# A change to a kernel

A Trainium2 kernel in Tile for eight cores. Each change is traced through the code before it is run; then its result is given, and at the end why.

## The inputs

From the reference program:

~~~python
kernel_name = 'mk_conv_seq_d2_conv_nchw96_r4_8a7427'
~~~

The reference program's inputs, by name, type and shape, before any split over the cores:

~~~text
x: bfloat16 [32, 24, 56, 56]
L0_conv_conv_w: bfloat16 [24, 1, 7, 7]
L0_conv_conv_b: bfloat16 [24]
L0_conv_ln_g: bfloat16 [24]
L0_conv_ln_b: bfloat16 [24]
L0_conv_w1: bfloat16 [24, 96]
L0_conv_b1: bfloat16 [96]
L0_conv_w2: bfloat16 [96, 24]
L0_conv_b2: bfloat16 [24]
L0_conv_layer_scale: bfloat16 [24, 1, 1]
L1_conv_fc1_w: bfloat16 [24, 24]
L1_conv_fc1_b: bfloat16 [24]
L1_conv_fc1_s: bfloat16 [24]
L1_conv_fc1_t: bfloat16 [24]
L1_conv_ew: bfloat16 [48, 48]
L1_conv_eb: bfloat16 [48]
L1_conv_es: bfloat16 [48]
L1_conv_et: bfloat16 [48]
L1_conv_fc2_w: bfloat16 [24, 48]
L1_conv_fc2_b: bfloat16 [24]
L1_conv_fc2_s: bfloat16 [24]
L1_conv_fc2_t: bfloat16 [24]
~~~

## The kernel

This version passes the check below. Parts that the changes do not touch are left out, as marked.

~~~python
import contextlib
import ml_dtypes
import numpy as np
import concourse.bass as bass
from concourse import mybir
BF = mybir.dt.bfloat16
F16 = mybir.dt.float16
F32 = mybir.dt.float32
ACT = mybir.ActivationFunctionType
OP = mybir.AluOpType
EN = mybir.EngineType
AX = mybir.AxisListType
PSUM = bass.MemoryType.PSUM
BIG = 30000.0
NPOS = 7
CH = 448
NT = 7
def input_shard_spec():
    return {"x": (("core_a", "core_b", "hbm"), None, None, None)}
def _tables():
    p = np.arange(128)
    ident = np.eye(128, dtype=np.float32)
# ... lines 23 to 25 left out
    same = (p[:, None] // 64) == (p[None, :] // 64)
# ... lines 27 to 37 left out
    blk = np.zeros((128, 4), np.float32)
# ... lines 39 to 45 left out
def kernel(tc, ins, outs):
# ... lines 47 to 53 left out
    with contextlib.ExitStack() as es_:
        const = es_.enter_context(tc.tile_pool(name="const", bufs=1))
        lnst = contextlib.ExitStack()
        ln = lnst.enter_context(tc.tile_pool(name="ln", bufs=1))
        mst = es_.enter_context(tc.manual_schedule(engines={EN.PE, EN.Activation, EN.DVE, EN.Pool, EN.SP}))
        cw = ln.tile([2, 12, 49], BF, name="cw")
        nc.sync.dma_start(out=cw[:].rearrange("a c k -> a (c k)"),
                          in_=ins["L0_conv_conv_w"][:, :, :, :].rearrange("(a c) o x y -> a (c o x y)", a=2))
        cbias = const.tile([1, 24], BF, name="cbias")
        nc.gpsimd.dma_start(out=cbias[:], in_=ins["L0_conv_conv_b"][:].unsqueeze(0))
        xs = ln.tile([128, 12, 4, 62], BF, name="xs")
# ... lines 65 to 67 left out
        qz = ln.tile([2, 2752], F32, name="qz")
# ... lines 69 to 72 left out
        ones = const.tile([128, 128], BF, name="ones")
        nc.vector.memset(ones[:], 1.0)
        ones1 = ones[0:1, :]
        T = ln.tile([128, 12 * 448], BF, name="T")
        def load_xs(c0, c1, engs):
            for b in range(4):
                for cg in range(2):
                    engs[cg].dma_start(out=xs[64 * cg : 64 * cg + 56, c0:c1, b, 3:59],
                                  in_=x[b, 12 * cg + c0 : 12 * cg + c1, :, :].rearrange("c h w -> h c w"))
        def load_T(c0, c1):
            n = 448 * (c1 - c0)
            src = qrow[0:2, 5 + 448 * c0 : 5 + 448 * c0 + n]
            nc.sync.dma_start(out=T[:, 448 * c0 : 448 * c0 + n],
                              in_=bass.AP(src.tensor, src.offset, [[src.ap[0][0], 2], [1, 64], [1, n]]))
# ... lines 87 to 91 left out
        for c0, c1 in ((0, 2), (2, 4), (4, 8), (8, 12)):
            load_T(c0, c1)
        cb = const.tile([128, 576], BF, name="cb")
        ident = cb[:, 0:128]
# ... lines 96 to 99 left out
        vn = const.tile([24, 10], BF, name="vn")
        names = ["L0_conv_ln_g", "L0_conv_ln_b", "L1_conv_fc1_s", "L1_conv_fc1_b", "L1_conv_fc1_t",
                 "L1_conv_fc2_s", "L1_conv_fc2_b", "L1_conv_fc2_t", "L0_conv_layer_scale", "L0_conv_b2"]
        def load_v(i, eng):
            a = ins[names[i]]
            a = a[:, :, :].rearrange("c a b -> c (a b)") if names[i] == "L0_conv_layer_scale" else a[:].unsqueeze(1)
            eng.dma_start(out=vn[:, i : i + 1], in_=a)
        w1n = const.tile([25, 96], BF, name="w1n")
        w2n = const.tile([96, 24], BF, name="w2n")
        fc1n = const.tile([24, 24], BF, name="fc1n")
        cf = const.tile([128, 134], F32, name="cf")
# ... lines 111 to 118 left out
        nc.scalar.dma_start(out=w1n[0:24, :], in_=ins["L0_conv_w1"][:, :])
        nc.scalar.dma_start(out=w1n[24:25, :], in_=ins["L0_conv_b1"][:].unsqueeze(0))
        nc.sync.dma_start(out=cb[:], in_=cb_d[:, :])
        nc.sync.dma_start(out=cf[:], in_=cf_d[:, :])
        xc = const.tile([128, 3136], BF, name="xc")
# ... lines 124 to 126 left out
        ewn = const.tile([48, 48], BF, name="ewn")
        nc.sync.dma_start(out=ewn[:], in_=ins["L1_conv_ew"][:, :])
        fc2n = const.tile([24, 48], BF, name="fc2n")
        nc.sync.dma_start(out=fc2n[:], in_=ins["L1_conv_fc2_w"][:, :])
        on = const.tile([48, 3], BF, name="on")
        for i, n in enumerate(["L1_conv_eb", "L1_conv_es", "L1_conv_et"]):
            nc.sync.dma_start(out=on[:, i : i + 1], in_=ins[n][:].unsqueeze(1))
        zT = const.tile([128, 2, 14, 2, 56], F16, name="zT")
        epsv = const.tile([128, 1], F32, name="epsv")
        nc.vector.memset(epsv[:], 1e-5)
        def ztile(name, shape, dt, dst=None):
            t_ = const.tile(shape, dt, name=name)
            nc.gpsimd.memset(t_[:], 0.0)
            return t_
        halfm = const.tile([128, 16], F32, name="halfm")
        nc.gpsimd.memset(halfm[:], -0.5)
        w1p = ztile("w1p", [128, 4, 96], BF)
        rep25 = ztile("rep25", [25, 4, 32], BF)
        f1r = ztile("f1r", [24, 4, 32], BF)
        f1bd = ztile("f1bd", [128, 128], BF)
        f1T = ztile("f1T", [24, 4, 32], F32)
        er = ztile("er", [48, 3, 32], BF)
        WA = ztile("WA", [128, 2, 64], BF)
        WS = ztile("WS", [128, 2, 64], BF)
        WB = ztile("WB", [128, 2, 48], BF)
        f2r = ztile("f2r", [24, 128], BF)
        fc2p = ztile("fc2p", [112, 2, 128], BF)
        z = const.tile([128, 2, 56, 32], F16, name="z")
        nc.gpsimd.memset(z[:, :, :, 24:32], 0.0)
        identh = const.tile([128, 128], F16, name="identh")
        blk4b = const.tile([128, 4], BF, name="blk4b")
        nc.gpsimd.tensor_copy(out=blk4b[:], in_=blk4)
        blk4h = blk4b[:]
        nc.gpsimd.tensor_copy(out=identh[:], in_=flip)
        nc.gpsimd.tensor_copy(out=rep25[:, :, 0:25], in_=ident[0:25, 0:25].unsqueeze(1).broadcast_to([25, 4, 25]))
        nc.gpsimd.tensor_copy(out=f1r[:, :, 0:24], in_=fc1n[:].unsqueeze(1).broadcast_to([24, 4, 24]))
        V = const.tile([128, 10], F32, name="V")
        lng, lnb, f1s, f1b, f1t, f2s, f2b, f2t, lsv, b2v = [V[:, i : i + 1] for i in range(10)]
        lnbp = const.tile([128, 1], F32, name="lnbp")
        w2Tl = const.tile([24, 96], F32, name="w2Tl")
        F2h = const.tile([96, 24], F16, name="F2h")
        F2l = const.tile([96, 24], BF, name="F2l")
        vb = const.tile([128, 1], F32, name="vb")
        ybias = const.tile([128, 1], F32, name="ybias")
        obias = const.tile([128, 1], F32, name="obias")
        w2l = const.tile([96, 24], BF, name="w2l")
        def acopy(o, i, **kw):
            nc.scalar.activation(out=o, in_=i, func=ACT.Copy, **kw)
        def prep_v(pw):
            nc.tensor.matmul(pw[:, 0:10], lhsT=rep[0:24, :], rhs=vn[:], start=True, stop=True)
            acopy(V[:], pw[:, 0:10])
            nc.gpsimd.tensor_tensor(out=lnbp[:], in0=lnb, in1=pad1, op=OP.add)
            nc.gpsimd.tensor_tensor(out=vb[:], in0=lsv, in1=b2v, op=OP.mult)
        def prep_w1(pw):
            nc.tensor.matmul(pw[:, 0:96], lhsT=rep25[:].rearrange("p a b -> p (a b)"), rhs=w1n[:], start=True, stop=True)
            for b in range(4):
                acopy(w1p[32 * b : 32 * b + 32, b, :], pw[32 * b : 32 * b + 32, 0:96])
        def prep_w2(pw):
            nc.tensor.matmul(pw[0:24, 0:96], lhsT=w2n[:], rhs=ident[0:96, 0:96], start=True, stop=True)
            nc.scalar.activation(out=w2Tl[:], in_=pw[0:24, 0:96], func=ACT.Identity, scale=lsv[0:24, :])
        def prep_fc1(pw):
            nc.tensor.matmul(pw[:, 0:24], lhsT=f1r[:].rearrange("p a b -> p (a b)"), rhs=ident[0:24, 0:24], start=True, stop=True)
            for b in range(4):
                acopy(f1bd[32 * b : 32 * b + 32, 32 * b : 32 * b + 24], pw[32 * b : 32 * b + 32, 0:24])
            acopy(f1T[:, :, 0:24], pw[0:24, 0:24].unsqueeze(1).broadcast_to([24, 4, 24]))
        def prep_F2(pw):
            nc.tensor.matmul(pw[0:96, 0:24], lhsT=w2Tl[:], rhs=f1T[:, 0, 0:24], start=True, stop=True)
            nc.vector.tensor_copy(out=F2h[:], in_=pw[0:96, 0:24])
            nc.vector.tensor_tensor(out=F2l[:], in0=pw[0:96, 0:24], in1=F2h[:], op=OP.subtract)
        def prep_yb(pw):
            nc.tensor.matmul(pw[:, 0:1], lhsT=f1T[:].rearrange("p a b -> p (a b)"), rhs=vb[0:24, :], start=True, stop=True)
            nc.vector.tensor_tensor(out=ybias[:], in0=pw[:, 0:1], in1=f1b, op=OP.add)
            nc.vector.tensor_scalar(out=ybias[:], in0=ybias[:], scalar1=f1s, scalar2=f1t, op0=OP.mult, op1=OP.add)
            nc.vector.tensor_tensor(out=ybias[:], in0=ybias[:], in1=pad2, op=OP.add)
        def flip_back(ip, wq, pz):
            n = 4 if wq < 3 else 2
            for k in range(n):
                wb = wq * 4 + k
                nc.tensor.matmul(pz[:, k, :], lhsT=z[:, ip, 4 * wb : 4 * wb + 4, :].rearrange("p a b -> p (a b)"), rhs=identh[:], start=True, stop=True)
            zo = zT[:, ip, wq * 4 : wq * 4 + n]
            zi = pz[:, 0:n, :].rearrange("p k (f h) -> p k f h", f=2)[:, :, :, 0:56]
            if ip == 0 or wq % 2 == 0:
                nc.scalar.activation(out=zo, in_=zi, func=ACT.Identity, scale=lng, bias=lnbp[:])
            else:
                nc.vector.tensor_scalar(out=zo, in0=zi, scalar1=lng, scalar2=lnbp[:], op0=OP.mult, op1=OP.add)
        with tc.tile_pool(name="ps1", bufs=1, space=PSUM) as ps1, \
             tc.tile_pool(name="psw", bufs=1, space=PSUM) as psw, \
             lnst:
            cps = [ps1.tile([128, 512], F32, name=f"cp{k}", tag=f"cp{k}") for k in range(4)]
            cp45 = ps1.tile([128, 2, 512], F32, name="cp45", tag="cp45")
            cps += [cp45[:, 0, :], cp45[:, 1, :]]
            stat = psw.tile([128, 512], F32, name="stat", tag="st")
            pw = psw.tile([128, 512], F32, name="pw", tag="pw")
            def warm(n):
                for _ in range(n):
                    nc.tensor.matmul(pw[:].rearrange("p (a b) -> p a b", a=4), lhsT=ones[:], rhs=ones[:].unsqueeze(1).broadcast_to([128, 4, 128]),
                                     start=True, stop=True)
            warm(9)
            sq0 = const.tile([1, 1], F32, name="sq0")
            nc.scalar.activation(out=sq0[:], in_=ones[0:1, 0:1], func=ACT.Sqrt)
            psum_ = ln.tile([128, 6, 112], F32, name="psum_")
            sq = [[ln.tile([128, 4, 56], BF, name=f"sq{ip}_{k}") for k in range(6)] for ip in range(2)]
            zc = [ln.tile([128, 4, 56], F32, name=f"zc{k}") for k in range(6)]
# ... lines 230 to 256 left out
            def bank(bk, ip):
                return cps[bk][:, 0:448].rearrange("p (c n) -> p c n", c=4)[:, :, 56 * ip : 56 * ip + 56]
            def center0(bk):
                nc.vector.scalar_tensor_tensor(out=zc[bk][:], in0=psum_[:, 0, 0:56].unsqueeze(1).broadcast_to([128, 4, 56]),
                                               scalar=-1.0 / 24, in1=bank(bk, 0), op0=OP.mult, op1=OP.add)
                nc.scalar.activation(out=sq[0][bk][:], in_=zc[bk][:], func=ACT.Square)
            def center1(bk):
                for m in (mh, ml):
                    nc.tensor.matmul(bank(bk, 1), lhsT=ident, rhs=m[:].unsqueeze(1).broadcast_to([128, 4, 56]),
                                     start=False, stop=(m is ml), skip_group_check=True)
            def square1(bk):
                nc.scalar.activation(out=sq[1][bk][:], in_=bank(bk, 1), func=ACT.Square)
            def squares(bk, ip):
                for c4 in range(4):
                    nc.tensor.matmul(svar[ip], lhsT=ident, rhs=sq[ip][bk][:, c4, :], start=(bk == 0 and c4 == 0),
                                     stop=(bk == 5 and c4 == 3), skip_group_check=True)
            def rstd(ip):
                nc.scalar.activation(out=rs[:, 56 * ip : 56 * ip + 56], in_=svar[ip], func=ACT.Sqrt, bias=epsv[:], scale=1.0 / 24)
            def scale(ip):
                r = rs[:, 56 * ip : 56 * ip + 56]
                nc.vector.reciprocal(out=r, in_=r)
                for bk in range(6):
                    c0 = 12 * (bk % 2) + 4 * (bk // 2)
                    nc.vector.tensor_tensor(
                        out=z[:, ip, :, c0 : c0 + 4].rearrange("p n c -> p c n"),
                        in0=zc[bk][:] if ip == 0 else bank(bk, 1),
                        in1=r.unsqueeze(1).broadcast_to([128, 4, 56]), op=OP.mult)
            for i in range(3):
                conv(i)
            for f, pt in ((prep_v, stat), (prep_fc1, pw), (prep_w2, stat), (prep_w1, pw)):
                f(pt)
            mh = ln.tile([128, 56], BF, name="mh")
            ml = ln.tile([128, 56], BF, name="ml")
            rs = ln.tile([128, 112], F32, name="rs")
            nc.vector.tensor_scalar(out=mh[:], in0=psum_[:, 0, 56:112], scalar1=-1.0 / 24, scalar2=None, op0=OP.mult)
            nc.vector.scalar_tensor_tensor(out=ml[:], in0=psum_[:, 0, 56:112], scalar=-1.0 / 24, in1=mh[:], op0=OP.mult, op1=OP.subtract)
            for bk in range(6):
                center0(bk)
# ... lines 295 to 305 left out
            rstd(1)
            nc.scalar.activation(out=sq0[:], in_=rs[0:1, 56:57], func=ACT.Gelu)
            scale(1)
            for wq in range(4):
                flip_back(0, wq, psw.tile([128, 4, 128], F32, name="pz", tag=("st", "pw")[wq % 2]))
        on32 = const.tile([48, 4], F32, name="on32")
        dw = const.tile([48, 24], F32, name="dw")
        er4 = const.tile([48, 3, 4, 32], BF, name="er4")
        def prep_edges0():
            nc.gpsimd.tensor_copy(out=on32[:, 0:3], in_=on[:])
            esv = on32[:, 1:2]
            nc.gpsimd.tensor_scalar(out=on32[:, 3:4], in0=on32[:, 0:1], scalar1=esv, scalar2=on32[:, 2:3], op0=OP.mult, op1=OP.add)
            nc.gpsimd.tensor_tensor(out=dw[:], in0=ewn[:, 0:24], in1=ewn[:, 24:48], op=OP.subtract)
            nc.gpsimd.tensor_scalar(out=er[:, 0, 0:24], in0=dw[:], scalar1=esv, scalar2=None, op0=OP.mult)
            nc.gpsimd.tensor_scalar(out=er[:, 1, 0:24], in0=ewn[:, 24:48], scalar1=esv, scalar2=None, op0=OP.mult)
            nc.gpsimd.tensor_scalar(out=er[:, 2, 0:24], in0=ewn[:, 0:24], scalar1=esv, scalar2=None, op0=OP.mult)
            nc.gpsimd.tensor_copy(out=er[:, 0, 24:25], in_=on32[:, 3:4])
            nc.gpsimd.tensor_tensor(out=er[:, 0, 25:26], in0=on32[:, 3:4], in1=er[:, 0, 24:25], op=OP.subtract)
            nc.gpsimd.tensor_copy(out=er[:, 2, 24:26], in_=er[:, 0, 24:26])
            nc.gpsimd.tensor_copy(out=er4[:], in_=er[:].unsqueeze(2).broadcast_to([48, 3, 4, 32]))
        prep_edges0()
        def prep_edges():
            pe = psm.tile([128, 3, 48], F32, name="pe", tag="sm")
            for kd in range(3):
                nc.tensor.matmul(pe[:, kd, :], lhsT=er4[:, kd].rearrange("p a b -> p (a b)"), rhs=ident[0:48, 0:48], start=True, stop=True)
            for kd, W in ((1, WB), (0, WA), (2, WS)):
                for b in range(4):
                    sl = slice(32 * b, 32 * b + 32)
                    nc.vector.tensor_copy(out=W[sl, b % 2, 0:48], in_=pe[sl, kd, :])
        def prep_out0():
            for j in range(2):
                nc.gpsimd.tensor_scalar(out=f2r[:, 64 * j : 64 * j + 48], in0=fc2n[:], scalar1=f2s[0:24, :], scalar2=None, op0=OP.mult)
            nc.gpsimd.tensor_scalar(out=obias[:], in0=f2s, scalar1=f2b, scalar2=f2t, op0=OP.mult, op1=OP.add)
            nc.gpsimd.tensor_tensor(out=obias[:], in0=obias[:], in1=vb[:], op=OP.add)
        prep_out0()
        def prep_out():
            pf2 = psm.tile([112, 24], F32, name="pf2", tag="sm")
            nc.tensor.matmul(pf2[:], lhsT=f2r[:, 0:112], rhs=ident[0:24, 0:24], start=True, stop=True)
            for j in range(2):
                for u in range(2):
                    b = 2 * (j ^ u) + u
                    nc.vector.tensor_copy(out=fc2p[64 * j : 64 * j + 48, u, 32 * b : 32 * b + 24], in_=pf2[64 * j : 64 * j + 48, :])
            pl = psm.tile([96, 24], F32, name="pl", tag="sm")
            nc.tensor.matmul(pl[:], lhsT=w2Tl[:], rhs=identf[0:24, 0:24], start=True, stop=True)
            nc.vector.tensor_copy(out=w2l[:], in_=pl[:])
        psm = es_.enter_context(tc.tile_pool(name="psm", bufs=2, space=PSUM, reuse_waits="tile"))
        psg = es_.enter_context(tc.tile_pool(name="psg", bufs=3, space=PSUM, reuse_waits="tile"))
        wk = es_.enter_context(tc.tile_pool(name="wk", bufs=2, reuse_waits="tile"))
        rcv = const.tile([128, 8, NT, CH], BF, name="rcv")
        ov = out[:, :, :, :].rearrange("(r b) c h w -> b c r (h w)", b=4)
        cc = es_.enter_context(tc.collective(replica_groups=[list(range(8))], shared_outs=[rcv[:]], sems=NT))
        offs = [0, 128, 256, 320]
        st = [dict() for _ in range(NT)]
        def wt(t, name, shape, dt, bufs=2):
            st[t][name] = wk.tile(shape, dt, name=name, bufs=bufs)
            return st[t][name]
        def wide():
            return psg.tile([128, 2, 512], F32, name="G")
        def fill(n):
            w = wide()
            for k in range(n):
                nc.tensor.matmul(w[:, k % 2, :].rearrange("p (a b) -> p a b", a=4), lhsT=ones[:], rhs=ones[:].unsqueeze(1).broadcast_to([128, 4, 128]),
                                 start=True, stop=True, skip_group_check=True)
        def hidden_mm(t, ip):
            h0 = 8 * t
            if ip == 0:
                wt(t, "g", [96, 4, CH], F16, 6)
            g = st[t]["g"]
            ph = st[t]["ph", ip] = wide()
            for hf in range(2):
                pv = ph[0:96, hf, 0:CH].rearrange("p (s r k) -> p s r k", s=7, r=8)
                for wp in range(4):
                    nc.tensor.matmul(pv[:, :, :, wp::4].rearrange("p s r k -> p s k r"), lhsT=w1p[:, wp, :],
                                     rhs=zT[:, ip, :, hf, h0 : h0 + 8], start=True, stop=True, skip_group_check=True)
        def hidden_act(t, ip):
            nc.scalar.activation(out=st[t]["g"][:, 2 * ip : 2 * ip + 2, :], in_=st[t]["ph", ip][0:96, :, 0:CH], func=ACT.Gelu)
        def hidden(t, ip):
            hidden_mm(t, ip)
            hidden_act(t, ip)
# ... lines 385 to 409 left out
        def norms(t):
            pn = (psm.tile([128, 4, 4], F32, name="pn", tag="sm")[:] if t != 1 else
                  wide()[:, 0, 0:16].rearrange("p (a b) -> p a b", a=4))
            parts = [(st[t]["ysq"], blk4)] if t < 2 else [(st[t]["yh"], blk4h), (st[t]["yl"], blk4h)]
            for k in range(4):
                for w, b4 in parts:
                    nc.tensor.matmul(pn[:, k, :], lhsT=w[:, offs[k] : offs[k] + 128], rhs=b4, start=(w is parts[0][0]), stop=(w is parts[-1][0]))
            st[t]["pn"] = pn
        def clamp(t):
            n2 = wt(t, "n2", [128, 16], F32)
            nc.vector.tensor_scalar(out=n2[:], in0=st[t]["pn"].rearrange("p a b -> p (a b)"), scalar1=1e-24, scalar2=None, op0=OP.max)
        def rsq(t):
            rn = wt(t, "rn", [128, 16], F32)
            nc.gpsimd.tensor_tensor(out=rn[:], in0=st[t]["n2"][:], in1=halfm[:], op=OP.pow)
            rh = wt(t, "rh", [128, 16], BF, 7)
            nc.gpsimd.tensor_copy(out=rh[:], in_=rn[:])
            rl = wt(t, "rl", [128, 16], BF, 7)
            nc.gpsimd.tensor_tensor(out=rl[:], in0=rn[:], in1=rh[:], op=OP.subtract)
        def rsq_first(t):
            sr = wt(t, "sr", [128, 16], F32)
            nc.scalar.activation(out=sr[:], in_=st[t]["n2"][:], func=ACT.Sqrt)
            rn = wt(t, "rn", [128, 16], F32)
            nc.vector.reciprocal(out=rn[:], in_=sr[:])
            rh = wt(t, "rh", [128, 16], BF, 7)
            nc.vector.tensor_copy(out=rh[:], in_=rn[:])
            rl = wt(t, "rl", [128, 16], BF, 7)
            nc.vector.tensor_tensor(out=rl[:], in0=rn[:], in1=rh[:], op=OP.subtract)
        def normed(t):
            pr = psm.tile([128, CH], F32, name="pr", tag="sm")
            for k in range(4):
                for r in (st[t]["rh"], st[t]["rl"]):
                    for b in range(4):
                        nc.tensor.matmul(pr[32 * b : 32 * b + 32, offs[k] : offs[k] + 128],
                                         lhsT=r[:, 4 * k + b : 4 * k + b + 1].broadcast_to([128, 32]), rhs=ident,
                                         start=(r is st[t]["rh"]), stop=(r is st[t]["rl"]), skip_group_check=True, tile_position=(0, 32 * b))
            st[t]["pr"] = pr
        def unit(t):
            xn = wt(t, "xn", [128, CH], F16)
            nc.vector.tensor_tensor(out=xn[:], in0=st[t]["y32"][:], in1=st[t]["pr"][:], op=OP.mult)
        def simil(t):
            xn = st[t]["xn"]
            st[t]["S"] = S = []
            for v in range(2):
                Sv = psm.tile([128, CH], F32, name="S", tag="sm")
# ... lines 454 to 461 left out
        def topk(t, v, mid=None):
            S = st[t]["S"][v]
            if v == 0:
                wt(t, "m8", [128, 2, NPOS, 8], F32)
                wt(t, "mask", [128, NPOS, 2, 64], BF)
            m8, mask = st[t]["m8"], st[t]["mask"]
            for p in range(NPOS):
                nc.vector.max(out=m8[:, v, p, :], in_=S[:, p * 64 : p * 64 + 64])
            if mid:
                mid()
            nc.vector.tensor_tensor(out=mask[:, :, v, :], in0=S[:].rearrange("p (s j) -> p s j", s=NPOS),
                                    in1=m8[:, v, :, 7:8].broadcast_to([128, NPOS, 64]), op=OP.is_ge)
        def masksT(t, ps=(0, NPOS)):
            mask = st[t]["mask"]
            if ps[0] == 0:
                wt(t, "mTs", [128, 896], BF)
            mT = wide()[:].rearrange("p a n -> p (a n)")
            for k in range(*ps):
                nc.tensor.matmul(mT[:, (k - ps[0]) * 128 : (k - ps[0]) * 128 + 128], lhsT=mask[:, k].rearrange("p a b -> p (a b)"), rhs=ident,
                                 start=True, stop=True, skip_group_check=True)
            nc.scalar.activation(out=st[t]["mTs"][:, ps[0] * 128 : ps[1] * 128], in_=mT[:, 0 : (ps[1] - ps[0]) * 128], func=ACT.Copy)
        def ranks(t, parts=(((0, 512), (512, 896)),)):
            for part in parts:
                if part[0][0] == 0:
                    wt(t, "rank", [128, 896], BF)
                pR = wide()[:].rearrange("p a n -> p (a n)")
                b0, b1 = part[0][0], part[-1][1]
                for c0, c1 in part:
                    nc.tensor.matmul(pR[:, c0 - b0 : c1 - b0], lhsT=tri, rhs=st[t]["mTs"][:, c0:c1], start=True, stop=True)
                nc.scalar.activation(out=st[t]["rank"][:, b0:b1], in_=pR[:, 0 : b1 - b0], func=ACT.Copy)
        def onehot(t, parts=((0, 896),)):
            if "OH" not in st[t]:
                wt(t, "OH", [128, 8, 896], BF)
            OH = st[t]["OH"]
            for c0, c1 in parts:
                for k in range(8):
                    nc.vector.tensor_scalar(out=OH[:, k, c0:c1], in0=st[t]["rank"][:, c0:c1], scalar1=65.0 + k, scalar2=None, op0=OP.is_equal)
        def nodesB(t):
            ybf = st[t]["ybf"]
            Bs = wt(t, "Bs", [128, NPOS, 2, 48], BF)
            pB = wide()
            wb = WB[:].rearrange("p a b -> p (a b)")
            for p in range(NPOS):
                for c0, c1 in (((0, 48), (48, 96)) if p == 3 else ((0, 96),)):
                    o = 96 * p + c0
                    for v in range(2):
                        sl = slice(64 * v, 64 * v + 64)
                        nc.tensor.matmul(pB[sl, o // 336, o % 336 : o % 336 + c1 - c0], lhsT=ybf[sl, p * 64 : p * 64 + 64], rhs=wb[sl, c0:c1],
                                         start=True, stop=True, skip_group_check=True, tile_position=(64 * v, 64 * v))
            nc.scalar.activation(out=Bs[:].rearrange("p k u o -> p (k u o)").rearrange("p (h c) -> p h c", h=2), in_=pB[:, :, 0:336], func=ACT.Copy)
        def hview(t, p):
            if t < NT - 1:
                if "H" not in st[t]:
                    wt(t, "H", [112, 9, 2, CH], BF)
                return st[t]["H"], 0, CH
            if "H0" not in st[t]:
                ha = wk.tile([112, 9, 2, CH], BF, name="H", bufs=2)
                hb = wk.tile([128, 8, 896], BF, name="OH", bufs=2)
                st[t]["H0"] = ha[:].rearrange("p a b n -> p (a b n)")[:, 0 : 9 * 512].rearrange("p (a b n) -> p a b n", a=9, b=2)
                st[t]["H1"] = hb[0:112].rearrange("p a n -> p (a n)")[:, 0 : 9 * 384].rearrange("p (a b n) -> p a b n", a=9, b=2)
            return (st[t]["H0"], 0, 256) if p < 4 else (st[t]["H1"], 256, CH)
        def gather(t, p):
            ybf, Bs, OH = st[t]["ybf"], st[t]["Bs"], st[t]["OH"]
            H, o, _ = hview(t, p)
            G = wide()
            for b in range(4):
                v, u = b // 2, b % 2
                j = v ^ u
                yb = ybf[64 * v : 64 * v + 64, p * 64 : p * 64 + 64].unsqueeze(1).broadcast_to([64, 8, 64])
                nc.tensor.matmul(G[64 * j : 64 * j + 64, u, :], lhsT=WA[64 * v : 64 * v + 64, u, :], rhs=yb, start=True, stop=False,
                                 skip_group_check=True, tile_position=(64 * v, 64 * j))
            for b in range(4):
                v, u = b // 2, b % 2
                j = v ^ u
                oh = OH[64 * v : 64 * v + 64, :, p * 128 + u * 64 : p * 128 + u * 64 + 64]
                nc.tensor.matmul(G[64 * j : 64 * j + 48, u, :], lhsT=Bs[64 * v : 64 * v + 64, p, u, :], rhs=oh, start=False, stop=True,
                                 skip_group_check=True, tile_position=(64 * v, 64 * j))
            nc.scalar.activation(out=H[:, 0:8, :, p * 64 - o : p * 64 - o + 64].rearrange("p k u i -> p u k i"),
                                 in_=G[0:112].rearrange("p u (k i) -> p u k i", k=8), func=ACT.Gelu)
        def selfterm(t):
            ybf = st[t]["ybf"]
            G = wide()
            for b in range(4):
                v, u = b // 2, b % 2
                j = v ^ u
                nc.tensor.matmul(G[64 * j : 64 * j + 64, u, 0:CH], lhsT=WS[64 * v : 64 * v + 64, u, :], rhs=ybf[64 * v : 64 * v + 64, :],
                                 start=True, stop=True, skip_group_check=True, tile_position=(64 * v, 64 * j))
            for p in ((0,) if t < NT - 1 else (0, 4)):
                H, c0, c1 = hview(t, p)
                nc.scalar.activation(out=H[:, 8, :, :], in_=G[0:112, :, c0:c1], func=ACT.Gelu)
        def tree(t, step):
            Hf = st[t]["H"][:].rearrange("p k w n -> p k (w n)")
            if step == 0:
                wt(t, "M4", [112, 4, 896], BF, 1)
                wt(t, "HM", [112, 2, CH], BF)
            M4, HM = st[t]["M4"], st[t]["HM"]
            o, i0, i1 = ((M4[:], Hf[:, 0:4], Hf[:, 4:8]), (M4[:, 0:2], M4[:, 0:2], M4[:, 2:4]), (M4[:, 0], M4[:, 0], M4[:, 1]),
                         (HM[:].rearrange("p w n -> p (w n)"), M4[:, 0], Hf[:, 8]))[step]
            nc.vector.tensor_tensor(out=o, in0=i0, in1=i1, op=OP.max)
        def ok(t):
            return 0 <= t < NT
        def tree_last(t, p):
            H, c0, c1 = hview(t, p)
            n = c1 - c0
            if p == 0:
                wt(t, "HM", [112, 2, CH], BF)
            M = wk.tile([112, 4, 896], BF, name="M4", bufs=1)[:, :, 0:512].rearrange("p k (u n) -> p k u n", u=2)
            HM = st[t]["HM"]
            for o, i0, i1 in ((M[:, :, :, 0:n], H[:, 0:4], H[:, 4:8]), (M[:, 0:2, :, 0:n], M[:, 0:2, :, 0:n], M[:, 2:4, :, 0:n]),
                              (M[:, 0, :, 0:n], M[:, 0, :, 0:n], M[:, 1, :, 0:n]), (HM[:, :, c0:c1], M[:, 0, :, 0:n], H[:, 8])):
                nc.vector.tensor_tensor(out=o, in0=i0, in1=i1, op=OP.max)
        def final_last(t):
            h0 = 8 * t
            g = st[t]["g"]
            pf = psm.tile([128, CH], F32, name="pf", tag="sm")
            st[t]["pf"] = pf
            pfn = pf[:].rearrange("p (r s k) -> p s r k", r=8, s=7)
            nc.tensor.matmul(pf[:], lhsT=ident, rhs=xc[:, h0 * 56 : h0 * 56 + CH], start=True, stop=False, skip_group_check=True)
            for b in range(4):
                nc.tensor.matmul(pfn[32 * b : 32 * b + 24], lhsT=w2l[:], rhs=g[:, b, :], start=False, stop=False,
                                 skip_group_check=True, tile_position=(0, 32 * b))
        def final_last2(t, p):
            HM, pf = st[t]["HM"], st[t]["pf"]
            pfn = pf[:].rearrange("p (r s k) -> p s r k", r=8, s=7)
            s0, s1 = ((0, 4), (4, 7))[p > 0]
            for u in range(2):
                nc.tensor.matmul(pfn[:, s0:s1], lhsT=fc2p[:, u, :], rhs=HM[:, u, s0 * 64 : s1 * 64], start=False, stop=(p > 0 and u == 1), skip_group_check=True)
        def final(t):
            HM = st[t]["HM"]
            pf = psm.tile([128, CH], F32, name="pf", tag="sm")
            st[t]["pf"] = pf
            pfn = pf[:].rearrange("p (r s k) -> p s r k", r=8, s=7)
            for u in range(2):
                nc.tensor.matmul(pfn, lhsT=fc2p[:, u, :], rhs=HM[:, u, :], start=(u == 0), stop=False, skip_group_check=True)
        def final2(t, on_act):
            h0 = 8 * t
            pf, g = st[t]["pf"], st[t]["g"]
            pfn = pf[:].rearrange("p (r s k) -> p s r k", r=8, s=7)
            xv = xc[:, h0 * 56 : h0 * 56 + CH]
            for b in range(4):
                nc.tensor.matmul(pfn[32 * b : 32 * b + 24], lhsT=w2l[:], rhs=g[:, b, :], start=False, stop=not on_act,
                                 skip_group_check=True, tile_position=(0, 32 * b))
            if on_act:
                nc.tensor.matmul(pf[:], lhsT=ident, rhs=xv, start=False, stop=True, skip_group_check=True)
        def final3(t, on_act):
            h0 = 8 * t
            pf = st[t]["pf"]
            xv = xc[:, h0 * 56 : h0 * 56 + CH]
            ot = wt(t, "ot", [128, CH], BF)
            if on_act:
                nc.scalar.activation(out=ot[:], in_=pf[:], func=ACT.Identity, bias=obias[:])
            else:
                nc.vector.scalar_tensor_tensor(out=ot[:], in0=pf[:], scalar=obias[:], in1=xv, op0=OP.add, op1=OP.add)
        def send(t):
            h0 = 8 * t
            inc = cc.remote_dma_broadcast_einops(rcv[:, :, t, :], st[t]["ot"][:], remote_sem=cc.sems[t], repeat="R p f -> S p R f")
            cc.wait_inc(cc.sems[t], inc, acquire=[rcv[:, :, t, :]])
            for b in range(4):
                nc.sync.dma_start(out=ov[b, :, :, h0 * 56 : h0 * 56 + CH], in_=rcv[32 * b : 32 * b + 24, :, t, :])
        def ok(t):
            return 0 <= t < NT
        hidden(0, 0)
        for wq in range(4):
            flip_back(1, wq, wide()[:, 0, :].rearrange("p (k h) -> p k h", k=4))
        for f in (prep_F2, prep_yb):
            f(psm.tile([128, 128], F32, name="pp", tag="sm"))
# ... lines 628 to 635 left out
        sq1 = const.tile([1, 1], F32, name="sq1")
# ... lines 637 to 660 left out
        for i in range(NT - 1):
# ... lines 662 to 665 left out
            def late(t):
                final(t)
                final2(t, True)
                final3(t, True)
                send(t)
            plan = [
                (c, lambda t: gather(t, 0)),
                (b_ if i == 0 else -1, simil),
                (b_, lambda t: topk(t, 0)),
                (c, lambda t: gather(t, 1)),
                (a, lambda t: hidden(t, 0)),
                (c if act else -1, lambda t: gather(t, 2)),
                (x_, norms),
                (b_, lambda t: topk(t, 1, (lambda: (clamp(x_), rsq(x_))) if ok(x_) else None)),
                (a, lambda t: hidden(t, 1)),
                (-1 if act else c, lambda t: gather(t, 2)),
                (c if act else -1, lambda t: gather(t, 3)),
                (d, lambda t: tree(t, 0)),
                (e, final),
                (-1 if act else c, lambda t: gather(t, 3)),
                (e, lambda t: final2(t, act)),
                (a, ystage),
                (e, lambda t: final3(t, act)),
                (e, send),
                (d, lambda t: tree(t, 1)),
                (b_, masksT),
                (c, lambda t: gather(t, 4)),
                (d, lambda t: tree(t, 2)),
                (-1 if act else x_, normed),
                (-1 if act else x_, unit),
                (b_, ranks),
                (d, lambda t: tree(t, 3)),
                (c, lambda t: gather(t, 5)),
                (x_ if act else -1, normed),
                (x_ if act else -1, unit),
                (b_, onehot),
                (b_, nodesB),
                (c, lambda t: gather(t, 6)),
                (c, selfterm),
                (x_, simil),
                (l, late),
            ]
            for t, f in plan:
                if ok(t):
                    f(t)
        c, d = NT - 1, NT - 2
        for k in range(4):
            tree(d, k)
        selfterm(c)
        gather(c, 0)
        gather(c, 1)
        gather(c, 2)
        gather(c, 3)
        tree_last(c, 0)
        gather(c, 4)
        gather(c, 5)
        final(d)
        final2(d, True)
        final3(d, True)
        send(d)
        gather(c, 6)
        final_last(c)
        final_last2(c, 0)
        tree_last(c, 4)
        final_last2(c, 4)
        final3(c, True)
        send(c)
~~~

## The check

Each version is built for the chip and then run in the instruction-level simulator with its race detector on. The run must end, and the outputs must be finite and agree with the reference within bounds. A version can fail by a data race, a semaphore race, a deadlock, NaN or inf, wrong values, a read of memory that it has not written, or a refusal by the build. The simulator fills memory that was never written with NaN and refuses most reads of bytes that still belong to an earlier tile. Tile gives a tile its slot at its first write; tiles of one tag take their slots in the order in which the code first writes them, while other ready work may be reordered; a deadlock over slots is found when the kernel is built.

## Change 1, to the kernel above

~~~diff
--- before.py
+++ after.py
@@ -146,11 +146,12 @@
         f1bd = ztile("f1bd", [128, 128], BF)
         f1T = ztile("f1T", [24, 4, 32], F32)
         er = ztile("er", [48, 3, 32], BF)
-        WA = ztile("WA", [128, 2, 64], BF)
-        WS = ztile("WS", [128, 2, 64], BF)
-        WB = ztile("WB", [128, 2, 48], BF)
-        f2r = ztile("f2r", [24, 128], BF)
-        fc2p = ztile("fc2p", [112, 2, 128], BF)
+        W3 = ztile("W3", [128, 3, 112], BF)
+        W2 = ztile("W2", [128, 2, 32], BF)
+        f2m = const.tile([24, 4, 32], BF, name="f2m")
+        f2s_ = ztile("f2s_", [24, 2, 4, 2, 16], BF)
+        FM = ztile("FM", [128, 2, 128], BF)
+        FS = ztile("FS", [128, 2, 128], BF)
         z = const.tile([128, 2, 56, 32], F16, name="z")
         nc.gpsimd.memset(z[:, :, :, 24:32], 0.0)
         identh = const.tile([128, 128], F16, name="identh")
@@ -311,6 +312,11 @@
         on32 = const.tile([48, 4], F32, name="on32")
         dw = const.tile([48, 24], F32, name="dw")
         er4 = const.tile([48, 3, 4, 32], BF, name="er4")
+        flag = [0, 1, 0, 0, 0, 1, 0]
+        def mq(b, f):
+            return (b + 2 * f) % 4
+        def sq_(v, s):
+            return s if v else 2 + s
         def prep_edges0():
             nc.gpsimd.tensor_copy(out=on32[:, 0:3], in_=on[:])
             esv = on32[:, 1:2]
@@ -328,23 +334,31 @@
             pe = psm.tile([128, 3, 48], F32, name="pe", tag="sm")
             for kd in range(3):
                 nc.tensor.matmul(pe[:, kd, :], lhsT=er4[:, kd].rearrange("p a b -> p (a b)"), rhs=ident[0:48, 0:48], start=True, stop=True)
-            for kd, W in ((1, WB), (0, WA), (2, WS)):
-                for b in range(4):
-                    sl = slice(32 * b, 32 * b + 32)
-                    nc.vector.tensor_copy(out=W[sl, b % 2, 0:48], in_=pe[sl, kd, :])
+            for b in range(4):
+                sl, u = slice(32 * b, 32 * b + 32), b % 2
+                nc.vector.tensor_copy(out=W3[sl, :, 32 * u : 32 * u + 32], in_=pe[sl, :, 0:32])
+                nc.vector.tensor_copy(out=W3[sl, :, 64 + 32 * u : 80 + 32 * u], in_=pe[sl, :, 32:48])
+                nc.vector.tensor_copy(out=W2[sl, :, 16 * u : 16 * u + 16], in_=pe[sl, 0:3:2, 32:48])
         def prep_out0():
-            for j in range(2):
-                nc.gpsimd.tensor_scalar(out=f2r[:, 64 * j : 64 * j + 48], in0=fc2n[:], scalar1=f2s[0:24, :], scalar2=None, op0=OP.mult)
+            nc.gpsimd.tensor_scalar(out=f2m[:], in0=fc2n[:, 0:32].unsqueeze(1).broadcast_to([24, 4, 32]), scalar1=f2s[0:24, :], scalar2=None, op0=OP.mult)
+            for u in range(2):
+                nc.gpsimd.tensor_scalar(out=f2s_[:, u, :, u, :], in0=fc2n[:, 32:48].unsqueeze(1).broadcast_to([24, 4, 16]), scalar1=f2s[0:24, :],
+                                        scalar2=None, op0=OP.mult)
             nc.gpsimd.tensor_scalar(out=obias[:], in0=f2s, scalar1=f2b, scalar2=f2t, op0=OP.mult, op1=OP.add)
             nc.gpsimd.tensor_tensor(out=obias[:], in0=obias[:], in1=vb[:], op=OP.add)
         prep_out0()
         def prep_out():
-            pf2 = psm.tile([112, 24], F32, name="pf2", tag="sm")
-            nc.tensor.matmul(pf2[:], lhsT=f2r[:, 0:112], rhs=ident[0:24, 0:24], start=True, stop=True)
-            for j in range(2):
-                for u in range(2):
-                    b = 2 * (j ^ u) + u
-                    nc.vector.tensor_copy(out=fc2p[64 * j : 64 * j + 48, u, 32 * b : 32 * b + 24], in_=pf2[64 * j : 64 * j + 48, :])
+            pf2 = psm.tile([128, 3, 24], F32, name="pf2", tag="sm")
+            nc.tensor.matmul(pf2[:, 0, :], lhsT=f2m[:].rearrange("p a b -> p (a b)"), rhs=ident[0:24, 0:24], start=True, stop=True)
+            for u in range(2):
+                nc.tensor.matmul(pf2[:, 1 + u, :], lhsT=f2s_[:, u].rearrange("p a b c -> p (a b c)"), rhs=ident[0:24, 0:24], start=True, stop=True)
+            for f in range(2):
+                for b in range(4):
+                    q = 32 * mq(b, f)
+                    nc.vector.tensor_copy(out=FM[q : q + 32, f, 32 * b : 32 * b + 24], in_=pf2[q : q + 32, 0, :])
+                for v in range(2):
+                    q = 32 * sq_(v, f)
+                    nc.vector.tensor_copy(out=FS[q : q + 32, f, 64 * v : 64 * v + 64].rearrange("p (u c) -> p u c", u=2)[:, :, 0:24], in_=pf2[q : q + 32, 1:3, :])
             pl = psm.tile([96, 24], F32, name="pl", tag="sm")
             nc.tensor.matmul(pl[:], lhsT=w2Tl[:], rhs=identf[0:24, 0:24], start=True, stop=True)
             nc.vector.tensor_copy(out=w2l[:], in_=pl[:])
@@ -498,78 +512,111 @@
                     nc.vector.tensor_scalar(out=OH[:, k, c0:c1], in0=st[t]["rank"][:, c0:c1], scalar1=65.0 + k, scalar2=None, op0=OP.is_equal)
         def nodesB(t):
             ybf = st[t]["ybf"]
-            Bs = wt(t, "Bs", [128, NPOS, 2, 48], BF)
-            pB = wide()
-            wb = WB[:].rearrange("p a b -> p (a b)")
+            Bs = wt(t, "Bs", [128, NPOS, 112], BF)
+            pB = wide()[:].rearrange("p a (k n) -> p (a k) n", n=128)
             for p in range(NPOS):
-                for c0, c1 in (((0, 48), (48, 96)) if p == 3 else ((0, 96),)):
-                    o = 96 * p + c0
-                    for v in range(2):
-                        sl = slice(64 * v, 64 * v + 64)
-                        nc.tensor.matmul(pB[sl, o // 336, o % 336 : o % 336 + c1 - c0], lhsT=ybf[sl, p * 64 : p * 64 + 64], rhs=wb[sl, c0:c1],
-                                         start=True, stop=True, skip_group_check=True, tile_position=(64 * v, 64 * v))
-            nc.scalar.activation(out=Bs[:].rearrange("p k u o -> p (k u o)").rearrange("p (h c) -> p h c", h=2), in_=pB[:, :, 0:336], func=ACT.Copy)
-        def hview(t, p):
-            if t < NT - 1:
-                if "H" not in st[t]:
-                    wt(t, "H", [112, 9, 2, CH], BF)
-                return st[t]["H"], 0, CH
-            if "H0" not in st[t]:
-                ha = wk.tile([112, 9, 2, CH], BF, name="H", bufs=2)
-                hb = wk.tile([128, 8, 896], BF, name="OH", bufs=2)
-                st[t]["H0"] = ha[:].rearrange("p a b n -> p (a b n)")[:, 0 : 9 * 512].rearrange("p (a b n) -> p a b n", a=9, b=2)
-                st[t]["H1"] = hb[0:112].rearrange("p a n -> p (a n)")[:, 0 : 9 * 384].rearrange("p (a b n) -> p a b n", a=9, b=2)
-            return (st[t]["H0"], 0, 256) if p < 4 else (st[t]["H1"], 256, CH)
-        def gather(t, p):
-            ybf, Bs, OH = st[t]["ybf"], st[t]["Bs"], st[t]["OH"]
-            H, o, _ = hview(t, p)
+                for v in range(2):
+                    sl = slice(64 * v, 64 * v + 64)
+                    nc.tensor.matmul(pB[sl, p, 0:112], lhsT=ybf[sl, p * 64 : p * 64 + 64], rhs=W3[sl, 1, :],
+                                     start=True, stop=True, skip_group_check=True, tile_position=(64 * v, 64 * v))
+            nc.scalar.activation(out=Bs[:], in_=pB[:, 0:NPOS, 0:112], func=ACT.Copy)
+        HB = [[("M", 0), ("M", 1), ("M", 2), ("M", 3), ("S", 0), ("S", 1)], [("M", 4), ("M", 5), ("M", 6), ("S", 2), ("S", 3)]]
+        HALL = [("M", p) for p in range(NPOS)] + [("S", q) for q in range(4)]
+        TILES = [(("M", 0), ("M", 1)), (("M", 2), ("S", 0)), (("M", 3), ("S", 1)), (("M", 4), ("M", 5)), (("M", 6), ("S", 2)), (("S", 3),)]
+        def hparts(t):
+            if "H" not in st[t]:
+                if t < NT - 1:
+                    st[t]["H"] = [(wk.tile([128, 9, 704], BF, name="H", bufs=2)[:].rearrange("p k (m i) -> p k m i", i=64), HALL)]
+                else:
+                    ha = wk.tile([128, 9, 704], BF, name="H", bufs=2)[:].rearrange("p k m -> p (k m)")
+                    hb = wk.tile([128, 8, 896], BF, name="OH", bufs=2)[:].rearrange("p a n -> p (a n)")
+                    st[t]["H"] = [(ha[:, 0 : 9 * 384].rearrange("p (k m i) -> p k m i", k=9, i=64), HB[0]),
+                                  (hb[:, 0 : 9 * 320].rearrange("p (k m i) -> p k m i", k=9, i=64), HB[1])]
+            return st[t]["H"]
+        def chains(t, blk, self_):
+            ybf = st[t]["ybf"]
+            kind, n = blk
+            res = []
+            def yv(v, p):
+                y = ybf[64 * v : 64 * v + 64, p * 64 : p * 64 + 64]
+                return y if self_ else y.unsqueeze(1).broadcast_to([64, 8, 64])
+            def oh(v, p, u):
+                return st[t]["OH"][64 * v : 64 * v + 64, :, p * 128 + u * 64 : p * 128 + u * 64 + 64]
+            def bs(v, p, c):
+                return st[t]["Bs"][64 * v : 64 * v + 64, p, c : c + 32]
+            for v in range(2):
+                sl = slice(64 * v, 64 * v + 64)
+                if kind == "M":
+                    for u in range(2):
+                        c = [(W3[sl, 2 * self_, 32 * u : 32 * u + 32], yv(v, n))]
+                        if not self_:
+                            c.append((bs(v, n, 32 * u), oh(v, n, u)))
+                        res.append((v, mq(2 * v + u, flag[n]), c))
+                else:
+                    for s_ in range(2):
+                        p = min(2 * n + s_, NPOS - 1)
+                        c = [(W2[sl, self_, :], yv(v, p))]
+                        if not self_:
+                            c += [(bs(v, p, 64), oh(v, p, 0)), (bs(v, p, 80), oh(v, p, 1))]
+                        res.append((v, sq_(v, s_), c))
+            return res
+        def edges(t, outs_, self_):
+            todo = [(o, v, q, c) for blk, o in outs_ for v, q, c in chains(t, blk, self_)]
+            for k in range(3):
+                for o, v, q, c in todo:
+                    if k < len(c):
+                        nc.tensor.matmul(o[32 * q : 32 * q + 32], lhsT=c[k][0], rhs=c[k][1], start=(k == 0), stop=(k == len(c) - 1),
+                                         skip_group_check=True, tile_position=(64 * v, 32 * q))
+        def gather(t, n):
             G = wide()
-            for b in range(4):
-                v, u = b // 2, b % 2
-                j = v ^ u
-                yb = ybf[64 * v : 64 * v + 64, p * 64 : p * 64 + 64].unsqueeze(1).broadcast_to([64, 8, 64])
-                nc.tensor.matmul(G[64 * j : 64 * j + 64, u, :], lhsT=WA[64 * v : 64 * v + 64, u, :], rhs=yb, start=True, stop=False,
-                                 skip_group_check=True, tile_position=(64 * v, 64 * j))
-            for b in range(4):
-                v, u = b // 2, b % 2
-                j = v ^ u
-                oh = OH[64 * v : 64 * v + 64, :, p * 128 + u * 64 : p * 128 + u * 64 + 64]
-                nc.tensor.matmul(G[64 * j : 64 * j + 48, u, :], lhsT=Bs[64 * v : 64 * v + 64, p, u, :], rhs=oh, start=False, stop=True,
-                                 skip_group_check=True, tile_position=(64 * v, 64 * j))
-            nc.scalar.activation(out=H[:, 0:8, :, p * 64 - o : p * 64 - o + 64].rearrange("p k u i -> p u k i"),
-                                 in_=G[0:112].rearrange("p u (k i) -> p u k i", k=8), func=ACT.Gelu)
+            blks = TILES[n]
+            edges(t, [(blk, G[:, k, :]) for k, blk in enumerate(blks)], 0)
+            for H, lay in hparts(t):
+                if blks[0] in lay:
+                    m = [lay.index(blk) for blk in blks]
+                    step = m[1] - m[0] if len(m) > 1 else 1
+                    nc.scalar.activation(out=H[:, 0:8, m[0] : m[-1] + 1 : step, :].rearrange("p k m i -> p m k i"),
+                                         in_=G[:, 0 : len(m), :].rearrange("p m (k i) -> p m k i", k=8), func=ACT.Gelu)
         def selfterm(t):
-            ybf = st[t]["ybf"]
-            G = wide()
-            for b in range(4):
-                v, u = b // 2, b % 2
-                j = v ^ u
-                nc.tensor.matmul(G[64 * j : 64 * j + 64, u, 0:CH], lhsT=WS[64 * v : 64 * v + 64, u, :], rhs=ybf[64 * v : 64 * v + 64, :],
-                                 start=True, stop=True, skip_group_check=True, tile_position=(64 * v, 64 * j))
-            for p in ((0,) if t < NT - 1 else (0, 4)):
-                H, c0, c1 = hview(t, p)
-                nc.scalar.activation(out=H[:, 8, :, :], in_=G[0:112, :, c0:c1], func=ACT.Gelu)
-        def tree(t, step):
-            Hf = st[t]["H"][:].rearrange("p k w n -> p k (w n)")
+            G = wide()[:].rearrange("p a n -> p (a n)")
+            c0 = 0
+            for H, lay in hparts(t):
+                for k in range(0, len(lay), 2):
+                    edges(t, [(blk, G[:, c0 + 64 * (k + j) : c0 + 64 * (k + j) + 64]) for j, blk in enumerate(lay[k : k + 2])], 1)
+                c0 += 64 * len(lay)
+            c0 = 0
+            for H, lay in hparts(t):
+                nc.scalar.activation(out=H[:, 8], in_=G[:, c0 : c0 + 64 * len(lay)].rearrange("p (m i) -> p m i", i=64), func=ACT.Gelu)
+                c0 += 64 * len(lay)
+        def tree(t, step, part=0):
+            H, lay = hparts(t)[part]
+            n = 64 * len(lay)
+            Hf = H.rearrange("p k m i -> p k (m i)")
             if step == 0:
-                wt(t, "M4", [112, 4, 896], BF, 1)
-                wt(t, "HM", [112, 2, CH], BF)
-            M4, HM = st[t]["M4"], st[t]["HM"]
-            o, i0, i1 = ((M4[:], Hf[:, 0:4], Hf[:, 4:8]), (M4[:, 0:2], M4[:, 0:2], M4[:, 2:4]), (M4[:, 0], M4[:, 0], M4[:, 1]),
-                         (HM[:].rearrange("p w n -> p (w n)"), M4[:, 0], Hf[:, 8]))[step]
+                st[t]["M4"] = wk.tile([128, 4, 704], BF, name="M4", bufs=1)
+                st[t]["HM", part] = wk.tile([128, 704], BF, name="HM", bufs=2)
+            M4, HM = st[t]["M4"][:, :, 0:n], st[t]["HM", part][:, 0:n]
+            o, i0, i1 = ((M4, Hf[:, 0:4], Hf[:, 4:8]), (M4[:, 0:2], M4[:, 0:2], M4[:, 2:4]), (M4[:, 0], M4[:, 0], M4[:, 1]),
+                         (HM, M4[:, 0], Hf[:, 8]))[step]
             nc.vector.tensor_tensor(out=o, in0=i0, in1=i1, op=OP.max)
-        def ok(t):
-            return 0 <= t < NT
-        def tree_last(t, p):
-            H, c0, c1 = hview(t, p)
-            n = c1 - c0
-            if p == 0:
-                wt(t, "HM", [112, 2, CH], BF)
-            M = wk.tile([112, 4, 896], BF, name="M4", bufs=1)[:, :, 0:512].rearrange("p k (u n) -> p k u n", u=2)
-            HM = st[t]["HM"]
-            for o, i0, i1 in ((M[:, :, :, 0:n], H[:, 0:4], H[:, 4:8]), (M[:, 0:2, :, 0:n], M[:, 0:2, :, 0:n], M[:, 2:4, :, 0:n]),
-                              (M[:, 0, :, 0:n], M[:, 0, :, 0:n], M[:, 1, :, 0:n]), (HM[:, :, c0:c1], M[:, 0, :, 0:n], H[:, 8])):
-                nc.vector.tensor_tensor(out=o, in0=i0, in1=i1, op=OP.max)
+        GROUPS = [("M", 0, (0, 2, 4, 6)), ("M", 0, (3,)), ("M", 1, (1, 5)), ("S", 0, (0, 1, 2, 3)), ("S", 1, (0, 1, 2))]
+        def fc2(t, part, start, stop):
+            H, lay = hparts(t)[part]
+            HMv = st[t]["HM", part][:].rearrange("p (m i) -> p m i", i=64)
+            pfn = st[t]["pf"][:].rearrange("p (r s k) -> p s r k", r=8, s=7)
+            mms = []
+            for kind, f, ns in GROUPS:
+                ns = [n for n in ns if (kind, n) in lay]
+                if not ns:
+                    continue
+                m = [lay.index((kind, n)) for n in ns]
+                ps = ns if kind == "M" else [2 * n + f for n in ns]
+                ms, pstep = (m[1] - m[0], ps[1] - ps[0]) if len(ns) > 1 else (1, 1)
+                mms.append((pfn[:, ps[0] : ps[-1] + 1 : pstep], (FM if kind == "M" else FS)[:, f, :],
+                            HMv[:, m[0] : m[-1] + 1 : ms, :].rearrange("p m (r k) -> p m r k", r=8)))
+            nm = sum(kind == "M" for kind, f, ns in GROUPS if any((kind, n) in lay for n in ns))
+            for k, (o, w, r) in enumerate(mms):
+                nc.tensor.matmul(o, lhsT=w, rhs=r, start=(start and k < nm), stop=(stop and k == len(mms) - 1), skip_group_check=True)
         def final_last(t):
             h0 = 8 * t
             g = st[t]["g"]
@@ -580,19 +627,11 @@
             for b in range(4):
                 nc.tensor.matmul(pfn[32 * b : 32 * b + 24], lhsT=w2l[:], rhs=g[:, b, :], start=False, stop=False,
                                  skip_group_check=True, tile_position=(0, 32 * b))
-        def final_last2(t, p):
-            HM, pf = st[t]["HM"], st[t]["pf"]
-            pfn = pf[:].rearrange("p (r s k) -> p s r k", r=8, s=7)
-            s0, s1 = ((0, 4), (4, 7))[p > 0]
-            for u in range(2):
-                nc.tensor.matmul(pfn[:, s0:s1], lhsT=fc2p[:, u, :], rhs=HM[:, u, s0 * 64 : s1 * 64], start=False, stop=(p > 0 and u == 1), skip_group_check=True)
         def final(t):
-            HM = st[t]["HM"]
-            pf = psm.tile([128, CH], F32, name="pf", tag="sm")
-            st[t]["pf"] = pf
-            pfn = pf[:].rearrange("p (r s k) -> p s r k", r=8, s=7)
-            for u in range(2):
-                nc.tensor.matmul(pfn, lhsT=fc2p[:, u, :], rhs=HM[:, u, :], start=(u == 0), stop=False, skip_group_check=True)
+            st[t]["pf"] = psm.tile([128, CH], F32, name="pf", tag="sm")
+            fc2(t, 0, True, False)
+        def ok(t):
+            return 0 <= t < NT
         def final2(t, on_act):
             h0 = 8 * t
             pf, g = st[t]["pf"], st[t]["g"]
@@ -700,7 +739,6 @@
                 (x_ if act else -1, unit),
                 (b_, onehot),
                 (b_, nodesB),
-                (c, lambda t: gather(t, 6)),
                 (c, selfterm),
                 (x_, simil),
                 (l, late),
@@ -715,18 +753,19 @@
         gather(c, 0)
         gather(c, 1)
         gather(c, 2)
+        for k in range(4):
+            tree(c, k)
         gather(c, 3)
-        tree_last(c, 0)
         gather(c, 4)
-        gather(c, 5)
         final(d)
         final2(d, True)
         final3(d, True)
         send(d)
-        gather(c, 6)
+        gather(c, 5)
         final_last(c)
-        final_last2(c, 0)
-        tree_last(c, 4)
-        final_last2(c, 4)
+        fc2(c, 0, False, False)
+        for k in range(4):
+            tree(c, k, 1)
+        fc2(c, 1, False, True)
         final3(c, True)
         send(c)
~~~

### Trace

1. Hunks in order.
 - Constants: `WA/WS/WB/f2r/fc2p` become `W3 [128,3,112]`, `W2 [128,2,32]`, `f2m`, `f2s_`, `FM`, `FS`.
 - Helpers `flag`, `mq`, `sq_` map a pair to a 32-partition quadrant.
 - `prep_edges`, `prep_out0`, `prep_out` fill the new weights, `prep_edges` and `prep_out` through tag "sm".
 - `nodesB` writes one 128-column cell per p.
 - `hview`, `gather`, `selfterm`, `tree`, `tree_last` become `hparts`, `chains`, `edges`, `gather` with six tiles, `selfterm`, `tree` with parts. Tags "H", "OH", "M4", "HM", "G".
 - `fc2` replaces the bodies of `final` and `final_last2`; it writes `pf`, one "sm" bank.
 - The plan loses `gather(t, 6)`; the tail is reordered.

2. Weights. Is every byte read written? `W3`, `W2`, `f2s_`, `FM`, `FS` are zeroed by `ztile`, and `f2m` is `const.tile` but `out=f2m[:]` covers all of [24,4,32]. In `W3`, columns 32u..32u+31 hold the main channels, 64..79 hold u=0's last 16, 96..111 hold u=1's, and 80..95 stay zero. So `bs(v, p, 64)` is [u0, zeros] and `bs(v, p, 80)` is [zeros, u1]. The index `W3[sl, 1, :]` is the old WB, 0 is WA, 2 is WS, and `pe[sl, 0:3:2]` gives W2 the same two. These are right.

3. `prep_out`. Three matmuls each write their own 24 columns of `pf2` and nothing accumulates, so a clear of bits does no harm. `FM[q : q+32, f, 32*b : 32*b+24]` uses q = 32·mq(b,f): f=0 gives b, f=1 gives (b+2)%4. `chains` places pair 2v+u at `mq(2 * v + u, flag[n])`, which agrees. `FS` uses `sq_`: v=0 gives quadrants 2, 3; v=1 gives 0, 1. Rows (u c) of `pf2[q.., 1+u]` are nonzero only for their own u. This agrees too.

4. `nodesB`. `pB` has eight cells of 128 fp32, four per bank; p=6 is cell 6, columns 256..367 of bank 1. None crosses a bank. The activation reads cells 0..6, columns 0..111, all written.

5. `gather`, trip 0: blocks (M,0) and (M,1) go to banks 0 and 1. M0 has v=0 on quadrants 0, 1 and v=1 on 2, 3; M1, with flag 1, is swapped. In each bank the two row tiles keep to different quadrants, and each quadrant has one accumulation chain. Trip 1: M2 and S0, S with three matmuls per quadrant, first with `start=(k == 0)`. Trip 5: S3 alone, p = min(6+s,6) = 6 for both s, so all 128 partitions are written. In `HALL`, M2 is 2 and S0 is 7, so the slice is `2:8:5`, two items. For the last strip, HB[0] gives 2 and 4, step 2. These fit.

6. Slots. H is 9·704·2 = 12672 bytes against 16128, M4 and HM shrink. `ha` needs 3456 elements of 6336, `hb` 2880 of 7168. At the tail H(6) takes H(4)'s slot; `hb` takes OH(5)'s slot, whose gathers came earlier. HM(6,1) needs HM(5)'s slot; `final(d)` reads HM(5) and is written before `tree(c, k, 1)`. M4 has one slot; trees on it follow one another on VectorE. No cycle shows. Tail part 0 is complete after gathers 0, 1, 2 (M0..M3, S0, S1) and `selfterm(c)`.

7. `selfterm`. Here blocks share a bank: M0 at columns 0..63 and M1 at 64..127 of bank 0. M0 with v=1 writes quadrant 2 from row tile 64; two instructions later M1 with v=0 writes quadrant 2 from row tile 0. The Trainium skill's PSUM page says that different row tiles may not write one bank × quadrant at once, and that such writes collide. The columns are disjoint, and queue order between row tiles does not close it. The old code put u in its own bank. This stays open as a hazard; whether the check's detector models it cannot be read from the code.

8. `final`, t=0: `fc2(t, 0, True, False)`. For HALL the five groups all exist, nm = 3, so `start=(start and k < nm)` is true for three matmuls into the single bank `pf`, each on all 128 output partitions:
 - k=0: start, writes s = 0, 2, 4, 6.
 - k=1: start, writes s = 3.
 - k=2: start, writes s = 1, 5.
 - k=3: S with f=0, no start, s = 0, 2, 4, 6.
 - k=4: S with f=1, no start, s = 1, 3, 5.

9. What does a second start do to the first group's columns? By the skill's PSUM page a starting matmul clears the written-bits of the whole 2 KiB bank on the quadrants it writes, keeping the data; a later matmul without start overwrites where the bit is clear. After k=1 the bits of s = 0, 2, 4, 6 are clear. After k=2 only s = 1, 5 are set. So k=3 overwrites s = 0, 2, 4, 6, and their 32 main channels' product is lost. At k=4, s = 1, 5 add and s = 3 is overwritten. After that all bits are set, and `final2` adds the `w2l` terms properly.

10. Could something restore the sums? `skip_group_check=True` leaves the flags as written, and no later matmul repeats `FM`. TensorE matmuls complete in program order, so the loss holds on every schedule. It holds for t = 0..5, five of seven window columns in each. The lost term is 32 of 48 hidden channels of the edge block, an ordinary-sized part of the output; values stay finite.

11. Last strip: `final_last` starts the bank once with `ident` over all 448 columns, then both `fc2` calls pass start False, so every product adds. Strip 6 is right, in contrast to step 8.

12. Weighing. The lost sums of steps 8 and 9 are certain from the flags. The row-tile overlap in step 7 would be met earlier but depends on detection. The forecast is finite output with wrong values in strips 0 to 5, with a PSUM conflict in `selfterm` as the next likeliest.

Verdict before the run: it gives wrong values (chance of passing: 14 in 100).

### Result

The version failed with a data race.

~~~text
concourse.bass_interp.WorkerRaceCondition: Worker process crashed during simulation: 1 (exit code 1), 2 (exit code 1), 3 (exit code 1), 4 (exit code 1), 5 (exit code 1), 6 (exit code 1), 7 (exit code 1), 8 (exit code 1)
Worker 1 raised bass_rust.PsumBankConflict: PSUM bank conflict (core 0): PE WRITE(G_1483) and the earlier PE WRITE(G_1483) both use PSUM bank 6, partitions 64-95, and nothing orders them: the earlier instruction is PE instruction #1767 and engine PE is only synchronized with PE instructions through #1709. PSUM collision: two Tensor Engine matmuls from different row tiles (stationary operands at SBUF partitions 64 and 0, tiling mode 64x32) write the same PSUM bank quadrant (partitions 64-95 and 64-95) without ordering. The PE array runs different row tiles of one tiling mode concurrently; on tr [cut]
Prior Instruction I-1486 :  PE Matmult out=[dt.float32@G_1483_set+65536:[[1024, 32], [1, 64]]] in=[dt.bfloat16@ybf_869_set+28672:[[448, 64], [1, 64]], dt.bfloat16@W3_190_set+21728:[[336, 64], [1, 32]]] start_tensor_calc=True stop_tensor_calc=True tile_size=(64, 32) tile_position=(64, 64) ldweights=False  layer=timed_kernel
Current Instruction I-1488 :  PE Matmult out=[dt.float32@G_1483_set+65600:[[1024, 32], [1, 64]]] in=[dt.bfloat16@ybf_869_set+64:[[448, 64], [1, 64]], dt.bfloat16@W3_190_set+224:[[336, 64], [1, 32]]] start_tensor_calc=True stop_tensor_calc=True tile_size=(64, 32) tile_position=(0, 64) ldweights=False  layer=timed_kernel
Prior Instruction Traceback:
File "kernel.py", line 748, in kernel
f(t)
File "kernel.py", line 585, in selfterm
edges(t, [(blk, G[:, c0 + 64 * (k + j) : c0 + 64 * (k + j) + 64]) for j, blk in enumerate(lay[k : k + 2])], 1)
File "kernel.py", line 568, in edges
nc.tensor.matmul(o[32 * q : 32 * q + 32], lhsT=c[k][0], rhs=c[k
~~~

## Trying a fix

Step 7 found this fault: I-1486 is M0, v=1, row tile 64, and I-1488 is M1, v=0, row tile 0. Both write partitions 64-95 of bank 6 from `selfterm`. Here the blocks with opposite quadrant maps are given separate banks. The lost sums of steps 8 and 9 are mended too, by one start.

~~~diff
--- before.py
+++ after.py
@@ -521,6 +521,6 @@
                                      start=True, stop=True, skip_group_check=True, tile_position=(64 * v, 64 * v))
             nc.scalar.activation(out=Bs[:], in_=pB[:, 0:NPOS, 0:112], func=ACT.Copy)
-        HB = [[("M", 0), ("M", 1), ("M", 2), ("M", 3), ("S", 0), ("S", 1)], [("M", 4), ("M", 5), ("M", 6), ("S", 2), ("S", 3)]]
-        HALL = [("M", p) for p in range(NPOS)] + [("S", q) for q in range(4)]
+        HB = [[("M", 0), ("M", 2), ("M", 3), ("M", 1), ("S", 0), ("S", 1)], [("M", 4), ("M", 6), ("M", 5), ("S", 2), ("S", 3)]]
+        HALL = [("M", p) for p in (0, 2, 4, 6, 3, 1, 5)] + [("S", q) for q in range(4)]
         TILES = [(("M", 0), ("M", 1)), (("M", 2), ("S", 0)), (("M", 3), ("S", 1)), (("M", 4), ("M", 5)), (("M", 6), ("S", 2)), (("S", 3),)]
         def hparts(t):
@@ -579,14 +579,18 @@
                                          in_=G[:, 0 : len(m), :].rearrange("p m (k i) -> p m k i", k=8), func=ACT.Gelu)
         def selfterm(t):
-            G = wide()[:].rearrange("p a n -> p (a n)")
-            c0 = 0
+            G = wide()
+            col = [0, 0]
+            acts = []
             for H, lay in hparts(t):
-                for k in range(0, len(lay), 2):
-                    edges(t, [(blk, G[:, c0 + 64 * (k + j) : c0 + 64 * (k + j) + 64]) for j, blk in enumerate(lay[k : k + 2])], 1)
-                c0 += 64 * len(lay)
-            c0 = 0
-            for H, lay in hparts(t):
-                nc.scalar.activation(out=H[:, 8], in_=G[:, c0 : c0 + 64 * len(lay)].rearrange("p (m i) -> p m i", i=64), func=ACT.Gelu)
-                c0 += 64 * len(lay)
+                m0 = 0
+                for g in range(2):
+                    blks = [blk for blk in lay if (1 if blk[0] == "S" else flag[blk[1]]) == g]
+                    c0, n = col[g], len(blks)
+                    edges(t, [(blk, G[:, g, c0 + 64 * j : c0 + 64 * j + 64]) for j, blk in enumerate(blks)], 1)
+                    acts.append((H[:, 8, m0 : m0 + n, :], G[:, g, c0 : c0 + 64 * n]))
+                    col[g] += 64 * n
+                    m0 += n
+            for o, i_ in acts:
+                nc.scalar.activation(out=o, in_=i_.rearrange("p (m i) -> p m i", i=64), func=ACT.Gelu)
         def tree(t, step, part=0):
             H, lay = hparts(t)[part]
@@ -615,7 +619,6 @@
                 mms.append((pfn[:, ps[0] : ps[-1] + 1 : pstep], (FM if kind == "M" else FS)[:, f, :],
                             HMv[:, m[0] : m[-1] + 1 : ms, :].rearrange("p m (r k) -> p m r k", r=8)))
-            nm = sum(kind == "M" for kind, f, ns in GROUPS if any((kind, n) in lay for n in ns))
             for k, (o, w, r) in enumerate(mms):
-                nc.tensor.matmul(o, lhsT=w, rhs=r, start=(start and k < nm), stop=(stop and k == len(mms) - 1), skip_group_check=True)
+                nc.tensor.matmul(o, lhsT=w, rhs=r, start=(start and k == 0), stop=(stop and k == len(mms) - 1), skip_group_check=True)
         def final_last(t):
             h0 = 8 * t
~~~

Bank 0 of `G` takes the five flag-0 M blocks, 320 columns; bank 1 takes M1, M5 and the S blocks, 384. Each quadrant of a bank then has one row tile. The new orders keep every slice in `gather` and `fc2` evenly stepped. One start clears the bank, and the M groups cover all seven window columns before S adds. The main risk is a further fault in the new layout, which has not yet been compared with the reference. Chance of passing: 84 in 100.

The patched version passed the check.

The run passed, so the layout and the flags together agree with the reference; the patched version was not run on a chip. It cures the conflict: in each bank of `G` each quadrant now has one row tile, with no wait added. It costs one more `selfterm` activation per layout, two in place of one. The start-flag hunk was not tested alone: no run shows that wrong values would have followed without it.

## Why change 1 failed

The rule is the Trainium skill's, on its PSUM page, and the message repeats it: different row tiles of one tiling mode may not write one bank × quadrant at once. The page measured error 1004 from four fp32 columns per matmul; these write 64. A chip is therefore at risk of that error and wrong data; not run there. Before the change, `G[64 * j : 64 * j + 64, u, 0:CH]` with j = v ^ u gave each half of a bank one row tile.

The trace in hindsight. Step 7 had the cause and left it open over whether the detector models it; step 12 ranked it under the lost sums. The check as printed runs a race detector, and the PSUM page names such a pair as an error and leaves it to software to synchronise the two. `selfterm(0)` also precedes `final(0)`, since the last step of `tree` needs `H[:, 8]`, so the conflict is met first.

Steps 8 to 10 name a second fault: `start=(start and k < nm)` gives three starts in one bank, which by the PSUM page loses the earlier groups' sums. No run shows it: the first failure came earlier, and the patched version mends both places at once. Step 5 checked `gather` soundly, one block per bank.

To carry over. When matmuls of different row tiles are repacked so that several blocks share a PSUM bank, list row tile against quadrant for each bank; two row tiles of one tiling mode on one quadrant are a conflict even at disjoint columns, unless a wait or an explicit drain orders the later write after the earlier one has completed; queue order alone is not enough.
